# A change to a kernel

A Trainium2 kernel in raw Bass. Each change is traced through the code before it is run; then its result is given, and at the end why.

## The inputs

From the reference program:

~~~python
kernel_name = 'mk_gnn_resnorm_d4_gnn_r64_e3e996'
~~~

The reference program's inputs, by name, type and shape:

~~~text
x: float32 [100000, 16]
src: int32 [50000]
dst: int32 [50000]
edge_attr_16: float32 [50000, 16]
edge_type_8: int32 [50000]
L0_gnn_W_msg: float32 [16, 256]
L0_gnn_b_msg: float32 [256]
L0_gnn_W_attn: float32 [16, 256]
L0_gnn_b_attn: float32 [256]
L1_gnn_W_tp: float32 [16, 16, 16]
L1_gnn_weight: float32 [16, 16]
L1_gnn_bias: float32 [16]
L2_gnn_eps1: float32 []
L2_gnn_w1a: float32 [16, 16]
L2_gnn_b1a: float32 [16]
L2_gnn_w1b: float32 [16, 16]
L2_gnn_b1b: float32 [16]
L2_gnn_eps2: float32 []
L2_gnn_w2a: float32 [16, 16]
L2_gnn_b2a: float32 [16]
L2_gnn_w2b: float32 [16, 16]
L2_gnn_b2b: float32 [16]
L3_gnn_edge_emb: float32 [8, 256]
L3_gnn_w_ih: float32 [48, 16]
L3_gnn_w_hh: float32 [48, 16]
L3_gnn_b_ih: float32 [48]
L3_gnn_b_hh: float32 [48]
~~~

## The kernel

This version passes the check below. Parts that the changes do not touch are left out, as marked.

~~~python
from contextlib import ExitStack
import concourse.bass as bass
from concourse import mybir
FP32 = mybir.dt.float32
BF16 = mybir.dt.bfloat16
I32 = mybir.dt.int32
FP16 = mybir.dt.float16
ALU = mybir.AluOpType
ACT = mybir.ActivationFunctionType
AX = mybir.AxisListType.X
P = 128
F = 16
N_NODES = 100000
N_EDGES = 50000
TYPES = 8
SLOTS = 56
NODE_TILE = P * SLOTS
NODE_TILES = -(-N_NODES // NODE_TILE)
NP = NODE_TILES * NODE_TILE
PACK = P // F
PACKS = SLOTS // PACK
W = SLOTS * F
ET = 512
TILES = -(-N_EDGES // ET)
EP = TILES * ET
SUB = ET // P
CH = 2
PARTS = 3
GJ = 7
G = GJ * P
GROUPS = EP // G
COLS = EP // P
BLOCK = P * PACK
BLOCKS = NP // BLOCK
SG = 8
SLOT_GROUPS = -(-(COLS + BLOCKS - 1) // (2 * SG)) * 2
TILE_GROUPS = COLS // SG
QUEUE = 4
SQ = -(-SLOT_GROUPS * SG // P)
SN = SQ * P
DST_PASSES = 3
# ... lines 42 to 47 stand in the diff
C_ID, C_TRI, C_BLK, C_TRASH, C_IOTA, C_SELO = 0, 128, 128 + G, 136 + G, 136 + G + GJ, 144 + G + GJ
C_N = C_SELO + F
# ... lines 50 to 53 left out
def build_program(nc, x, ef, wlog, repcon, src_t, dst_t, next_t, src_row, dst_row, prev_row, type_row, first_row,
# ... lines 55 to 57 left out
    with ctx:
        def sb(name, shape, dt=FP32):
            return ctx.enter_context(nc.sbuf_tensor(name, shape, dt))
        def sem(name):
            return ctx.enter_context(nc.semaphore(name))
        def pair(name):
            return [sem(name + "0"), sem(name + "1")]
        def dram(name, shape, dt=FP32):
# ... lines 66 to 72 stand in the diff
        cst = sb("cst", [P, C_N])
        prm = sb("prm", [P, A_N])
        repsel = sb("repsel", [PARTS * F, CH * P], BF16)
        identb = sb("identb", [P, P], BF16)
        ident = cst[:, C_ID:C_ID + P]
        selo = cst[:, C_SELO:C_SELO + F]
        zero = sb("zero", [P, W])
        wl = sb("wl", [F + 1, 2 * CH * P])
        UNIT, N_UNITS, N_ACC = 1024, 20, -(-(BLOCKS + 1) * P // 1024)
# ... lines 82 to 87 stand in the diff
        unit = [arena[:, k * UNIT:(k + 1) * UNIT] for k in range(N_UNITS - 2)]
        spare = [arena[:, k * UNIT:(k + 1) * UNIT] for k in range(N_ACC, N_UNITS)]
        spare += [extra[:, k * UNIT:(k + 1) * UNIT] for k in range(8)]
        prep = [extra[:, k * COLS:(k + 1) * COLS] for k in range(11)]
        ka, kb, ko, kspare, vrow, vcnt = (prep[k].bitcast(I32) for k in range(6))
        kt, kd, kt2, vsum, ones = prep[6:11]
# ... lines 94 to 99 stand in the diff
        sl_t = sb("sl_t", [P, SQ])
        sl_b = sb("sl_b", [P, SQ])
# ... lines 102 to 105 left out
        sl_row = sb("sl_row", [3 * SQ, P], I32)
        offs = sb("offs", [1, 3 * SN], I32)
        picks = sb("picks", [1, SLOT_GROUPS, SG + 1], I32)
        relp = sb("relp", [P, SN])
        relj = sb("relj", [P, SN])
# ... lines 111 to 131 left out
        final = lambda t: by_half(t)[:, :, ET:ET + 1]
        at_mx = (N_UNITS - 2) * UNIT
# ... lines 134 to 150 stand in the diff
        yout = [sb(f"yout{b}", [P, W]) for b in range(2)]
        vv = sb("vv", [P, W])
        xm = sb("xm", [P, W])
        st = sb("st", [P, 6, SLOTS])
        wbk = [sb(f"wb{k}", [P, 4 * F * F]) for k in range(2)]
        bd = [sb(f"bd{k}", [P, P]) for k in range(4)]
        bdg = [sb(f"bdg{k}", [P, 4 * P]) for k in range(2)]
# ... lines 158 to 163 stand in the diff
        tmask = [sb(f"tmask{b}", [P, SG, TYPES]) for b in range(2)]
        oneh, placed, zt = ([spare[2 * k + b] for b in range(2)] for k in range(3))
        ztT = [spare[6], extra[:, COLS * F:COLS * F + UNIT]]
        sq = tile_of(0)
        rin = [edge_in[:, b * 2 * ET:b * 2 * ET + W] for b in range(2)]
# ... lines 169 to 174 left out
                          for k, a in enumerate((6, 7)))
        ps = [ctx.enter_context(nc.psum_tensor(f"ps{k}", [P, 1024], FP32)) for k in range(4)]
# ... lines 177 to 187 stand in the diff
        xT_ps, xT_sb, h_ps, h_sb, wa_ps, wm_ps = (sem(n) for n in ("xT_ps", "xT_sb", "h_ps", "h_sb", "wa_ps", "wm_ps"))
        e2_done, m_first, m_done, e1_done, w_done, r_done, p_first, q_first = (
            sem(n) for n in ("e2_done", "m_first", "m_done", "e1_done", "w_done", "r_done", "p_first", "q_first"))
        p_done, c_done, q_done, den_done, num_done, ln_done, inv_done, rat_done = (
            sem(n) for n in ("p_done", "c_done", "q_done", "den_done", "num_done", "ln_done", "inv_done", "rat_done"))
# ... lines 193 to 217 stand in the diff
        g_y, g_tps, g_tsb, g_hps, g_hsb, g_ops, g_o = (
            sem(n) for n in ("g_y", "g_tps", "g_tsb", "g_hps", "g_hsb", "g_ops", "g_o"))
# ... lines 220 to 223 left out
            return isinstance(i, int)
        def inside(i, c, n):
# ... lines 226 to 231 stand in the diff
            for t in range(first, loop_from):
                step(0, t)
            with eng.Fori(loop_from // 2, loop_to // 2) as i:
                step(i, 0)
                step(i, 1)
            for t in range(loop_to, last):
                step(0, t)
        NODE_HALF = NODE_TILES // 2
        def node_steps(eng, step, peeled=1):
# ... lines 241 to 250 left out
        def group_steps(eng, step):
            steps(eng, step, 0, 2, GROUPS - 2, GROUPS)
        def ntile(t):
            return bass.ds(t * NODE_TILE, NODE_TILE)
        def rows(table, i, c):
            return table[ntile(2 * i + c), :].rearrange("(g p j) f -> p g (j f)", g=PACKS, p=P)
        def tiled(buf):
            return buf.rearrange("p (g q) -> p g q", g=PACKS)
# ... lines 259 to 266 left out
        def multiply(eng, o, products, x_tile, g, k):
            s0 = g * PACK + 2 * k
            return eng.tensor_tensor(o.rearrange("p (s u w) -> p s u w", s=2, u=F),
                                     products.rearrange("p (s u w) -> p s u w", s=2, u=F),
# ... lines 271 to 277 stand in the diff
        loads_before = [sum(len(n) for n in node_loads[:k]) * NODE_HALF for k in range(NODE_PHASES + 1)]
        def node_count(ph, i, c):
# ... lines 280 to 285 left out
        def _(sp):
            def wait(sem_, value):
                sp.wait_ge(sem_, value)
                if not static(value):
                    sp.nop(nofuse=True)
# ... lines 291 to 302 left out
            sp.dma_start(srci[:, :], src_t).then_inc(src_in, 16)
            wait(zero_made, 1)
# ... lines 305 to 322 stand in the diff
                if later(i, c, 2):
                    wait(x_gathered, 32 * SUB * nth(i, c))
                sp.dma_start(xidx[:, :], src_t[:, bass.ds((2 * i + c) * SUB, 2 * SUB)]).then_inc(xidx_in, 16)
            def load_step(i, c):
# ... lines 327 to 336 left out
                if inside(i, c - 4, TILES):
                    b = c % 2
                    if later(i, c - 4, 2):
# ... lines 340 to 347 stand in the diff
            def node_stage(ph):
                def load_one(i, c, buf, table, done):
# ... lines 350 to 364 left out
                def step(i, c):
                    d = (c + 1) % 2
                    i1 = i + (c + 1) // 2
                    if ph >= 2 and inside(i, c + 3, NODE_TILES):
# ... lines 369 to 375 stand in the diff
                        load_late(i + 1, c)
# ... lines 377 to 381 left out
                    load(1, 0)
# ... lines 383 to 400 stand in the diff
                    wait(d_gathered[n % QUEUE], 16 * SG * (n // QUEUE + 1))
                    sp.nop(nofuse=True).then_inc(tiles_ready, 1)
                wait(acc_done, (ACC_ZEROS + SG * SLOT_GROUPS) * (k + 1))
# ... lines 404 to 418 stand in the diff
            for q in range(SQ):
                pool.indirect_dma_start(grow[:, q * P:(q + 1) * P].bitcast(I32), None,
                                        dst_row.rearrange("(t e) -> t e", e=P),
                                        bass.IndirectOffsetOnAxis(ap=sl_ti[:, q:q + 1], axis=0)).then_inc(v_rows, 16)
            def step(i, c):
                if c % 2:
                    gather(i, c + 3)
                if inside(i, c - 5, TILES):
                    b = (c - 5) % 2
                    pool.wait_ge(ft_sb, 2 * i + c - 5 + 1)
                    pool.wait_ge(fidx_in[b], 16 * (nth(i, c - 5) + 1))
                    pool.nop(nofuse=True)
                    for k in range(SUB):
                        pool.indirect_dma_start(ft_t, bass.IndirectOffsetOnAxis(ap=fidx[b][:, k:k + 1], axis=0),
                                                fts[b][:, k * F:(k + 1) * F], None).then_inc(ft_scattered[b], 16)
            def gather(i, c):
                if not inside(i, c, TILES):
                    return
                pool.wait_ge(xidx_in, 16 * (nth(i, c) + 1))
                if later(i, c, 2):
                    pool.wait_ge(split_done, 5 * nth(i, c))
                pool.nop(nofuse=True)
                for k in range(2 * SUB):
                    pool.indirect_dma_start(xg[:, k, :], None, x,
                                            bass.IndirectOffsetOnAxis(ap=xidx[:, k:k + 1], axis=0)
                                            ).then_inc(x_gathered, 16)
            gather(0, 0)
# ... lines 446 to 481 stand in the diff
                if k == 0:
                    pool.wait_ge(src_in, 16)
# ... lines 484 to 492 left out
            def bilinear(i, c):
                wait_loaded(pool, 1, i, c)
                for g in range(PACKS):
                    n = pack_count(i, c, g)
                    for k in range(1, 4):
                        pool.wait_ge(b_read[k], n + 1)
# ... lines 499 to 505 stand in the diff
        @block.scalar
        def _(act):
            def step(i, c):
# ... lines 509 to 566 left out
            def both(eng, body):
                with eng.Fori(0, NODE_HALF) as i:
# ... lines 569 to 583 stand in the diff
                need = act.alloc_register(f"need{k}")
# ... lines 585 to 717 left out
        def _(pe):
# ... lines 719 to 765 left out
            def transpose(i, c):
                if not inside(i, c, TILES):
                    return
                n = 2 * i + c
                pe.wait_ge(split_done, 5 * (nth(i, c) + 1))
                if later(i, c, 1):
                    pe.wait_ge(xT_sb, n)
                for k in range(SUB):
                    last = pe.matmul(ps[3][0:PARTS * F, k * P:(k + 1) * P],
                                     xp[:, c % 2 * SUB + k, :, :].rearrange("p a f -> p (a f)"), identb[:, :],
                                     start=True, stop=True)
                last.then_inc(xT_ps, 1)
            transpose(0, 0)
            softmax_steps(pe, step)
            def both(body):
                with pe.Fori(0, NODE_HALF) as i:
# ... lines 782 to 801 stand in the diff
                def turn(g):
# ... lines 803 to 820 left out
                def slots(i, c):
                    b = c % 2
                    pe.wait_ge(oneh_done, 2 * i + base + c + 1)
                    pe.wait_ge(placed_done, 2 * i + base + c + 1)
                    for h in range(2):
                        if later(i, c, 1) or k:
                            pe.wait_ge(acc_done, 2 * SG * i + SG * (base + c - 1) + SG // 2 * (h + 1)
                                       + ACC_ZEROS * (k + later(i, c, 1)))
                        for j in range(SG // 2 * h, SG // 2 * (h + 1)):
                            last = pe.matmul(ps[2][:, j * P:(j + 1) * P], oneh[b][:, j * P:(j + 1) * P],
                                             placed[b][:, j * P:(j + 1) * P], start=True, stop=True)
                        last.then_inc(slot_ps, 1)
# ... lines 833 to 843 left out
            def turn(i, c, g):
# ... lines 845 to 847 left out
                par_ = n_par(c, g)
                if g == 0:
# ... lines 850 to 857 stand in the diff
                    par_ = n_par(c, g)
# ... lines 859 to 909 left out
        def _(dve):
# ... lines 911 to 918 left out
            dve.wait_ge(keys_in, 32)
            dve.tensor_tensor(kd, ka, kb, ALU.is_equal).then_inc(k_same, 1)
# ... lines 921 to 944 stand in the diff
            dve.wait_ge(v_n, SQ)
            dve.tensor_scalar(sl_t[:, :], sl_n[:, :], -1.0, 0.0, ALU.add, ALU.max).then_inc(v_t, 1)
# ... lines 947 to 951 left out
            dve.tensor_scalar(sl_tab[:, 0:SQ], sl_b[:, :], float(BLOCKS), float(P), ALU.min, ALU.mult).then_inc(v_off, 1)
            dve.tensor_scalar(sl_tab[:, SQ:2 * SQ], sl_t[:, :], float(F), None, ALU.mult).then_inc(v_off, 1)
# ... lines 954 to 960 stand in the diff
            dve.wait_ge(v_turned, 1)
            dve.tensor_copy(sl_row[:, :], ps[3][0:3 * SQ, 0:P]).then_inc(row_made, 1)
            dve.wait_ge(v_b, 2)
            dve.wait_ge(v_rows, 16 * SQ)
            for q in range(SQ):
                at = slice(q * P, (q + 1) * P)
                dve.tensor_scalar(gint[:, at].bitcast(I32), grow[:, at].bitcast(I32), sl_base[:, q:q + 1], None,
                                  ALU.subtract).then_inc(v_rel, 1)
            dve.wait_ge(v_rel, SQ)
            dve.tensor_scalar(gj.bitcast(I32), gint.bitcast(I32), PACK - 1, None, ALU.bitwise_and).then_inc(v_rel, 1)
# ... lines 971 to 976 stand in the diff
            dve.tensor_copy(typ[:, :], ps[2][:, 0:COLS]).then_inc(slots_done, 1)
            dve.wait_ge(offs_in, 16)
# ... lines 979 to 984 stand in the diff
            blk = cst[:, C_BLK:C_BLK + PACK]
            bmask = blk.unsqueeze(2).broadcast_to((P, PACK, F))
# ... lines 987 to 1008 left out
            for j in range(PACK):
# ... lines 1010 to 1015 stand in the diff
                n = nth(i, c)
# ... lines 1017 to 1081 left out
            slots = lambda t: t.rearrange("p (k f) -> p k f", f=F)
            over = lambda t: t.unsqueeze(2).broadcast_to((P, SLOTS, F))
            def wait_yout(ph, i, c):
                if ph or later(i, c, 2):
                    dve.wait_ge(stored[c], i * 16 + 16 * NODE_HALF * ph)
# ... lines 1087 to 1124 stand in the diff
                                      ALU.subtract).then_inc(kdf_done, 1)
                    dve.wait_ge(eq_done, n + 1)
                    dve.wait_ge(kdf_done, n + 1)
                    dve.scalar_tensor_tensor(kmd[:, :], cnt[b][:, :], 1.5, kdf[:, :], ALU.is_gt,
# ... lines 1129 to 1137 stand in the diff
                iota = cst[:, C_IOTA:C_IOTA + TYPES].unsqueeze(1)
                by_slot = lambda t: t.rearrange("p (s q) -> p s q", s=SG)
                if k == 0:
                    dve.wait_ge(slots_done, 3)
                dve.memset(acc, 0.0).then_inc(acc_done, ACC_ZEROS)
                n_slots = SLOT_GROUPS * SG
# ... lines 1144 to 1150 stand in the diff
                        return
                    b = g % 2
# ... lines 1153 to 1191 left out
                def step(i, c):
                    place(i, c)
                    if typed:
                        place_types(c + 3)
                    one_hot(i, c + 1)
                    collect(i, c)
# ... lines 1198 to 1204 left out
                else:
                    steps(dve, step, 0, 2, SLOT_GROUPS - 2, SLOT_GROUPS)
            def first(i, c):
# ... lines 1208 to 1213 stand in the diff
                if not inside(i, c, NODE_TILES):
# ... lines 1215 to 1341 left out
    tiled = lambda w: np.tile(w, (PACK, 1))
# ... lines 1343 to 1365 left out
    ], axis=1)
# ... lines 1367 to 1374 left out
        "src_t": edge_tiles(src), "dst_t": edge_tiles(dst),
# ... lines 1376 to 1388 left out
~~~

## The check

Each version is built for the chip and then run in the instruction-level simulator with its race detector on. The run must end, and the outputs must be finite and agree with the reference within bounds. A version can fail by a data race, a semaphore race, a deadlock, NaN or inf, wrong values, a read of memory that it has not written, or a refusal by the build. The simulator fills memory that was never written with NaN and refuses most reads of bytes that still belong to an earlier tile. The race detector takes semaphore waits and drains, with what follows from them, as order. Queue order serves between TensorE's matmuls and transposes, except in the row-tile case below; on another engine it does not order a compute instruction's write after an earlier compute instruction's read, whatever the distance. It also counts as data races, when nothing orders them, two engines on one PSUM bank and 32-partition quadrant, reads included; two matmuls from different row tiles of one tiling mode into one bank and quadrant; and two Pool instructions in which different Q7 cores both read or both write the same 16 partitions, the cores being counted from each operand's start partition. A wait on an engine's compute instruction covers its earlier compute instructions. Most reads of SBUF or PSUM bytes last written under another tensor's name are refused, padding included.

## Change 1, to the kernel above

~~~diff
--- before.py
+++ after.py
@@ -42,6 +42,9 @@
 LOOP_FROM, LOOP_TO, DEPTH = 6, TILES - 4, 5
 CLEARS = (LOOP_TO - LOOP_FROM) // 2
 CLEAR_SLOTS = -(-(NP + G) // (CLEARS * P))
+TABLES = 2
+AHEAD = 13
+EXPAND_TO = SLOT_GROUPS - AHEAD - 1
 CLEAR_ROWS = CLEAR_SLOTS * P
 EPS = 1e-5
 FAR = -1e30
@@ -66,7 +69,8 @@
             return nc.dram_tensor(name, shape, dt).ap()
         x1_t, x2_t, h_t, x3_t = (dram(n, [NP, F]) for n in ("x1_t", "x2_t", "h_t", "x3_t"))
         ft_t = dram("ft_t", [NP + EP, F])
-        sums_all = dram("sums_all", [CLEARS * CLEAR_ROWS, F])
+        sums = [dram(f"sums{k}", [CLEARS * CLEAR_ROWS, F]) for k in range(TABLES)]
+        rel_t = dram("rel_t", [SN, P], BF16)
         slot_rows = dram("slot_rows", [3 * SQ, P], I32)
         far_row = dram("far_row", [EP + 1])
         ftidx_t = dram("ftidx_t", [P, COLS], I32)
@@ -82,6 +86,7 @@
         arena = sb("arena", [P, N_UNITS * UNIT + 4])
         extra = sb("extra", [P, 8 * UNIT])
         acc = arena[:, 0:(BLOCKS + 1) * P]
+        x1s = acc
         prm16 = arena[0:F, 0:F + F * P]
         repf = arena[0:PARTS * F, 3 * UNIT:3 * UNIT + CH * P]
         node_of = arena[:, 4 * UNIT:5 * UNIT]
@@ -94,6 +99,7 @@
         early = arena[:, 6 * UNIT:12 * UNIT]
         grow, gint, gj, growt, relp_s, relj_s, type_s = (early[:, k * SQ * P:(k + 1) * SQ * P] for k in range(7))
         kjunk = [early[:, 7 * SQ * P + k * COLS:7 * SQ * P + (k + 1) * COLS] for k in range(SQ)]
+        rel_b = early[:, 7 * SQ * P + SQ * COLS:7 * SQ * P + SQ * COLS + SQ * P // 2].bitcast(BF16)
         sl_i = sb("sl_i", [P, SQ], I32)
         sl_s = sb("sl_s", [P, SQ])
         sl_n = sb("sl_n", [P, SQ])
@@ -134,17 +140,12 @@
         mx = [arena[:, at_mx + b * (UNIT + 2):at_mx + (b + 1) * (UNIT + 2)].rearrange("p (h e) -> p h e", h=CH)
               for b in range(2)]
         fts = [sb(f"fts{b}", [P, SUB * F]) for b in range(2)]
-        gidx = [sb(f"gidx{b}", [P, GJ], I32) for b in range(2)]
-        krow = [unit[b][:, 0:G].bitcast(I32) for b in range(2)]
         kcol = [sb(f"kcol{b}", [P, GJ], I32) for b in range(2)]
         kcf = [sb(f"kcf{b}", [P, GJ]) for b in range(2)]
-        EQ0 = [P * (J * (J + 1) // 2) for J in range(GJ + 1)]
-        eqm = [extra[:, b * 4 * UNIT:b * 4 * UNIT + EQ0[GJ]] for b in range(2)]
         cnt = [sb(f"cnt{b}", [P, GJ]) for b in range(2)]
         kdf = sb("kdf", [P, GJ])
         kmd = sb("kmd", [P, GJ])
         sidx = [sb(f"sidx{b}", [P, GJ], I32) for b in range(2)]
-        yg = [sb(f"yg{b}", [P, GJ, F]) for b in range(2)]
         cmb = [sb(f"cmb{b}", [P, GJ, F]) for b in range(2)]
         xin = [sb(f"xin{b}", [P, W]) for b in range(2)]
         ain = [sb(f"ain{b}", [P, W]) for b in range(2)]
@@ -158,6 +159,13 @@
         bgate = sb("bgate", [P, 4, F])
         flat = lambda t: t.rearrange("p a b -> p (a b)")
         tile_of = lambda k: spare[k][:, 0:W]
+        krow = [t[:, 0:G].bitcast(I32) for t in ain]
+        eqm = [t[:, 0:G] for t in yout]
+        y_sum = extra[:, 0:COLS * F]
+        red = extra[:, COLS * F:COLS * F + SG * F]
+        turned_oneh, xblk = ([spare[2 * k + b] for b in range(2)] for k in range(2))
+        masked = spare[4]
+        rel_row = [spare[5 + b][:, 0:UNIT // 2].bitcast(BF16) for b in range(2)]
         dy = extra[:, 0:COLS * F].rearrange("p (t f) -> p t f", f=F)
         jmask = edge_in.bitcast(BF16)[:, 0:SLOT_GROUPS * SG * PACK]
         io_8 = sb("io_8", [P, P])
@@ -177,11 +185,10 @@
         ysl = [ps[3][:, 512 * b:512 * b + P] for b in range(2)]
         msg, io_p = ps[1][:, 0:P], ps[1][:, 512:512 + P]
         block = ctx.enter_context(nc.Block())
-        cst_in, keys_in, zero_made, first_made, spare_made = (
-            sem(n) for n in ("cst_in", "keys_in", "zero_made", "first_made", "spare_made"))
+        cst_in, keys_in, zero_made, first_made = (sem(n) for n in ("cst_in", "keys_in", "zero_made", "first_made"))
         ft_zero, sums_zero = sem("ft_zero"), sem("sums_zero")
-        k_same, k_far, k_d, k_m, k_idx = (sem(n) for n in ("k_same", "k_far", "k_d", "k_m", "k_idx"))
-        far_out, ftidx_out, next_in = sem("far_out"), sem("ftidx_out"), sem("next_in")
+        k_same, k_far, k_m, k_idx = (sem(n) for n in ("k_same", "k_far", "k_m", "k_idx"))
+        tables_out, next_in = sem("tables_out"), sem("next_in")
         w_tp, w_made, w_bias = sem("w_tp"), sem("w_made"), sem("w_bias")
         main_in, fidx_in = pair("main_in"), pair("fidx_in")
         xidx_in, x_gathered = sem("xidx_in"), sem("x_gathered")
@@ -193,25 +200,27 @@
         split_done, casts = sem("split_done"), sem("casts")
         ft_ps, ft_sb = sem("ft_ps"), sem("ft_sb")
         ft_scattered = pair("ft_scattered")
-        sum_in, y_gathered = pair("sum_in"), pair("y_gathered")
-        first_in, row_made, counted, v_shift, v_sum, v_ones, v_s, v_n, v_t, v_b, v_idx = (
-            sem(n) for n in ("first_in", "row_made", "counted", "v_shift", "v_sum", "v_ones", "v_s", "v_n", "v_t", "v_b", "v_idx"))
-        v_rows, v_rel, v_cast, v_turned, v_off, slots_done, rows_out, offs_in, src_in, type_in = (
-            sem(n) for n in ("v_rows", "v_rel", "v_cast", "v_turned", "v_off", "slots_done", "rows_out", "offs_in",
+        sum_in, rel_in, added = pair("sum_in"), pair("rel_in"), pair("added")
+        y_zero, blk_done, turned_done, expand_ps, masked_done, red_done, y_done_all = (
+            sem(n) for n in ("y_zero", "blk_done", "turned_done", "expand_ps", "masked_done", "red_done", "y_done_all"))
+        first_in, row_made, counted, v_shift, v_ones, v_n, v_t, v_b, v_idx = (
+            sem(n) for n in ("first_in", "row_made", "counted", "v_shift", "v_ones", "v_n", "v_t", "v_b", "v_idx"))
+        v_rows, v_rel, v_cast, v_turned, v_off, slots_done, offs_in, src_in, type_in = (
+            sem(n) for n in ("v_rows", "v_rel", "v_cast", "v_turned", "v_off", "slots_done", "offs_in",
                              "src_in", "type_in"))
         d_gathered = [sem(f"d_gathered{q}") for q in range(QUEUE)]
         picked, tiles_ready, io_done, mask_done, y_copied = (
             sem(n) for n in ("picked", "tiles_ready", "io_done", "mask_done", "y_copied"))
         oneh_done, placed_done, slot_ps, acc_done = (
             sem(n) for n in ("oneh_done", "placed_done", "slot_ps", "acc_done"))
-        kcf_done, eq_done, kdf_done, kmd_done, sidx_done, comb_ps, comb_sb, added = (
-            sem(n) for n in ("kcf_done", "eq_done", "kdf_done", "kmd_done", "sidx_done", "comb_ps", "comb_sb", "added"))
+        kcf_done, eq_done, kdf_done, kmd_done, sidx_done, comb_ps, comb_sb = (
+            sem(n) for n in ("kcf_done", "eq_done", "kdf_done", "kmd_done", "sidx_done", "comb_ps", "comb_sb"))
         tmask_done, zt_done, ztT_ps, ztT_sb, ym_ps, msg_done = (
             sem(n) for n in ("tmask_done", "zt_done", "ztT_ps", "ztT_sb", "ym_ps", "msg_done"))
         ACC_ZEROS = 1
         node_in, late_in, stored = pair("node_in"), pair("late_in"), pair("stored")
-        v_done, s_sum, s_xm, s_sq, s_vs, s_ve, s_sd, s_rs, y_done = (
-            sem(n) for n in ("v_done", "s_sum", "s_xm", "s_sq", "s_vs", "s_ve", "s_sd", "s_rs", "y_done"))
+        v_done, s_own, s_xm, s_sq, s_ve, s_sd, y_done = (
+            sem(n) for n in ("v_done", "s_own", "s_xm", "s_sq", "s_ve", "s_sd", "y_done"))
         b_tps, b_tsb, b_ps, b_pool, b_z, b_zb = (
             sem(n) for n in ("b_tps", "b_tsb", "b_ps", "b_pool", "b_z", "b_zb"))
         b_read = [sem(f"b_read{k}") for k in range(4)]
@@ -226,6 +235,10 @@
             return not static(i) or 0 <= 2 * i + c < n
         def later(i, c, least=0):
             return not static(i) or 2 * i + c >= least
+        def landed(k, i, c):
+            return i * GJ + (GJ * c + TABLES - 1 - k) // TABLES
+        def expand_steps(eng, step):
+            steps(eng, step, 0, 2, EXPAND_TO // 2 * 2, GROUPS)
         def nth(i, c):
             return i + c // 2
         def steps(eng, step, first, loop_from, loop_to, last):
@@ -271,7 +284,7 @@
                                      x_tile.rearrange("p (k f) -> p k f", f=F)[:, s0:s0 + 2, :].unsqueeze(3)
                                      .broadcast_to((P, 2, F, F)), ALU.mult)
         NODE_PHASES = 5
-        node_loads = [[(xin, x), (ain, ft_t)], [(xin, x1_t), (ain, sums_all)], [(xin, x2_t), (ain, None)],
+        node_loads = [[(xin, x), (ain, ft_t)], [(xin, x1_t), (ain, sums[0]), (rin, sums[1])], [(xin, x2_t), (ain, None)],
                       [(xin, h_t), (ain, None)], [(rin, x3_t), (ain, None)]]
         late_loads = {3: (rin, x2_t), 4: (xin, x3_t)}
         node_store = [x1_t, x2_t, h_t, x3_t, out]
@@ -305,18 +318,21 @@
             for t in range(NODE_TILES):
                 sp.dma_start(rows(ft_t, 0, t), tiled(zero[:, :])).then_inc(ft_zero, 16)
             wait(k_far, 1)
-            sp.dma_start(far_row[0:EP].rearrange("(p c) -> p c", p=P), kt).then_inc(far_out, 16)
-            sp.dma_start(far_row[EP:EP + 1].rearrange("(a n) -> a n", a=1), zero[0:1, 0:1]).then_inc(far_out, 16)
-            wait(far_out, 32)
+            sp.dma_start(far_row[0:EP].rearrange("(p c) -> p c", p=P), kt).then_inc(tables_out, 16)
+            sp.dma_start(far_row[EP:EP + 1].rearrange("(a n) -> a n", a=1), zero[0:1, 0:1]).then_inc(tables_out, 16)
+            wait(tables_out, 32)
             sp.dma_start(ka, dst_t).then_inc(next_in, 16)
             sp.dma_start(kb, next_t).then_inc(next_in, 16)
             wait(k_idx, 1)
-            sp.dma_start(ftidx_t, ko).then_inc(ftidx_out, 16)
-            wait(ftidx_out, 16)
+            sp.dma_start(ftidx_t, ko).then_inc(tables_out, 16)
+            wait(tables_out, 48)
             wait(row_made, 1)
-            sp.dma_start(slot_rows, sl_row[:, :]).then_inc(rows_out, 16)
-            wait(rows_out, 16)
+            sp.dma_start(slot_rows, sl_row[:, :]).then_inc(tables_out, 16)
+            wait(tables_out, 64)
             sp.dma_start(offs[:, :], slot_rows.rearrange("(b a) p -> b (a p)", b=1)).then_inc(offs_in, 16)
+            wait(v_cast, 4)
+            sp.dma_start(rel_t.rearrange("(q p) e -> p q e", p=P), rel_b.rearrange("p (q e) -> p q e", q=SQ)
+                         ).then_inc(tables_out, 16)
             def load_xidx(i, c):
                 if not inside(i, c, TILES):
                     return
@@ -340,8 +356,10 @@
                         wait(ft_scattered[b], 16 * SUB * nth(i, c - 4))
                     sp.dma_start(fidx[b][:, :], ftidx_t[:, bass.ds((2 * i + c - 4) * SUB, SUB)]).then_inc(fidx_in[b], 16)
                 if not static(i) and c == 0:
-                    sp.dma_start(sums_all[bass.ds((i - LOOP_FROM // 2) * CLEAR_ROWS, CLEAR_ROWS), :]
-                                 .rearrange("(p k) f -> p (k f)", p=P), zero[:, 0:CLEAR_SLOTS * F]).then_inc(sums_zero, 16)
+                    for k in range(TABLES):
+                        sp.dma_start(sums[k][bass.ds((i - LOOP_FROM // 2) * CLEAR_ROWS, CLEAR_ROWS), :]
+                                     .rearrange("(p k) f -> p (k f)", p=P), zero[:, 0:CLEAR_SLOTS * F]
+                                     ).then_inc(sums_zero, 16)
             load_xidx(0, 0)
             load_xidx(0, 2)
             softmax_steps(sp, load_step)
@@ -369,7 +387,8 @@
                         free(i1, d)
                         load(i1 + 1, d)
                     wait(y_done, node_count(ph, i, c) + 1)
-                    sp.dma_start(rows(node_store[ph], i, c), tiled(yout[c][:, :])).then_inc(stored[c], 16)
+                    made = yout[c][:, :] if ph else x1s[:, bass.ds((2 * i + c) * W, W)]
+                    sp.dma_start(rows(node_store[ph], i, c), tiled(made)).then_inc(stored[c], 16)
                     if inside(i, c + 2, NODE_TILES):
                         if ph < 2:
                             load(i + 1, c)
@@ -383,18 +402,35 @@
                 node_steps(sp, step, peeled=2)
                 for c in range(2):
                     wait(stored[c], 16 * NODE_HALF * (ph + 1))
-            def sum_by_source(gather_row, key_t, key_row):
-                def step(i, c):
+            def sum_by_source(key_t, key_row):
+                def load_keys(i, c):
+                    if not inside(i, c, GROUPS):
+                        return
                     b = c % 2
                     if later(i, c, 2):
-                        wait(y_gathered[b], 16 * GJ * nth(i, c))
                         wait(sidx_done, 2 * i + c - 1)
                     cols = bass.ds((2 * i + c) * GJ, GJ)
-                    sp.dma_start(gidx[b][:, :], gather_row[:, cols]).then_inc(sum_in[b], 16)
                     sp.dma_start(kcol[b][:, :], key_t[:, cols]).then_inc(sum_in[b], 16)
                     sp.dma_start(krow[b], key_row[bass.ds((2 * i + c) * G, G)].rearrange("(a n) -> a n", a=1)
                                  .broadcast_to((P, G))).then_inc(sum_in[b], 16)
-                group_steps(sp, step)
+                def load_rel(i, c):
+                    if not inside(i, c, SLOT_GROUPS):
+                        return
+                    if later(i, c, 2):
+                        wait(turned_done, 2 * i + c - 1)
+                    sp.dma_start(rel_row[c % 2], rel_t[bass.ds((2 * i + c) * SG, SG), :]
+                                 .rearrange("(a s) e -> a (s e)", a=1).broadcast_to((P, SG * P))
+                                 ).then_inc(rel_in[c % 2], 16)
+                def step(i, c):
+                    load_rel(i, c + AHEAD + 2)
+                    load_keys(i, c + 2)
+                load_rel(0, 0)
+                load_rel(0, 1)
+                load_keys(0, 0)
+                load_keys(0, 1)
+                for n in range(2, AHEAD + 2):
+                    load_rel(0, n)
+                expand_steps(sp, step)
             def sum_by_destination(k):
                 for g in range(TILE_GROUPS):
                     n = TILE_GROUPS * k + g
@@ -404,15 +440,16 @@
             for b in range(2):
                 wait(ft_scattered[b], 16 * SUB * TILES // 2)
             node_stage(0)
-            sum_by_source(dst_t, src_t, src_row)
-            wait(added, 16 * GJ * GROUPS)
+            sum_by_source(src_t, src_row)
+            for k in range(TABLES):
+                wait(added[k], 16 * GJ * GROUPS // TABLES)
             node_stage(1)
             for k in range(DST_PASSES):
                 sum_by_destination(k)
                 node_stage(k + 2)
         @block.gpsimd
         def _(pool):
-            pool.iota(kspare, pattern=[[P, COLS]], base=NP, channel_multiplier=1).then_inc(spare_made, 1)
+            pool.iota(kspare, pattern=[[P, COLS]], base=NP, channel_multiplier=1).then_inc(counted, 1)
             pool.iota(vcnt, pattern=[[1, COLS]], base=0, channel_multiplier=0).then_inc(counted, 1)
             pool.iota(sl_i[:, :], pattern=[[P, SQ]], base=0, channel_multiplier=1).then_inc(counted, 1)
             pool.wait_ge(v_idx, 1)
@@ -446,36 +483,21 @@
             gather(0, 2)
             pool.wait_ge(ft_zero, 16 * NODE_TILES)
             softmax_steps(pool, step)
-            def sum_by_source(table):
-                for b in range(2):
-                    pool.wait_ge(stored[b], 16 * NODE_HALF)
-                def gather(i, c):
-                    if not inside(i, c, GROUPS):
-                        return
-                    b = c % 2
-                    pool.wait_ge(sum_in[b], 48 * (nth(i, c) + 1))
-                    if later(i, c, 2):
-                        pool.wait_ge(comb_ps, 2 * i + c - 1)
-                    pool.nop(nofuse=True)
+            pool.memset(y_sum, 0.0).then_inc(y_zero, 1)
+            pool.memset(x1s[:, BLOCKS * P:(BLOCKS + 1) * P], 0.0).then_inc(y_zero, 1)
+            def sum_by_source():
+                pool.wait_ge(sums_zero, 16 * CLEARS * TABLES)
+                for n in range(GROUPS):
+                    pool.wait_ge(comb_sb, n + 1)
+                    pool.wait_ge(sidx_done, n + 1)
                     for j in range(GJ):
-                        pool.indirect_dma_start(yg[b][:, j, :], None, table,
-                                                bass.IndirectOffsetOnAxis(ap=gidx[b][:, j:j + 1], axis=0)
-                                                ).then_inc(y_gathered[b], 16)
-                def step(i, c):
-                    gather(i, c + 2)
-                    b = c % 2
-                    pool.wait_ge(comb_sb, 2 * i + c + 1)
-                    pool.wait_ge(sidx_done, 2 * i + c + 1)
-                    if later(i, c, 1):
-                        pool.wait_ge(added, 16 * GJ * (2 * i + c))
-                    pool.nop(nofuse=True)
-                    for j in range(GJ):
-                        pool.indirect_dma_start(sums_all, bass.IndirectOffsetOnAxis(ap=sidx[b][:, j:j + 1], axis=0),
-                                                cmb[b][:, j, :], None, compute_op=ALU.add).then_inc(added, 16)
-                gather(0, 0)
-                gather(0, 1)
-                pool.wait_ge(sums_zero, 16 * CLEARS)
-                group_steps(pool, step)
+                        t = n * GJ + j
+                        if t >= TABLES:
+                            pool.wait_ge(added[t % TABLES], 16 * (t // TABLES))
+                        pool.indirect_dma_start(sums[t % TABLES],
+                                                bass.IndirectOffsetOnAxis(ap=sidx[n % 2][:, j:j + 1], axis=0),
+                                                cmb[n % 2][:, j, :], None, compute_op=ALU.add
+                                                ).then_inc(added[t % TABLES], 16)
             def sum_by_destination(k, table):
                 for b in range(2):
                     pool.wait_ge(stored[b], 16 * NODE_HALF * (k + 2))
@@ -499,7 +521,7 @@
                         if has_packs_before(i, c, g):
                             pool.wait_ge(b_z, 4 * (n - 1) + k + 1)
                         multiply(pool, pool_prod[k - 1], raw[k - 1], xin[c][:, :], g, k).then_inc(b_pool, 1)
-            sum_by_source(x1_t)
+            sum_by_source()
             node_steps(pool, bilinear)
             for k, table in enumerate((x2_t, h_t, x3_t)):
                 sum_by_destination(k, table)
@@ -569,15 +591,34 @@
                     body(i, 0)
                     body(i, 1)
             def sum_by_source():
+                def copy_blocks(i, c):
+                    if not inside(i, c, SLOT_GROUPS):
+                        return
+                    b = c % 2
+                    _, at = nc.values_load_multi_w_load_instructions(
+                        offs[0:1, bass.ds((2 * i + c) * SG, SG)], engines=[mybir.EngineType.Activation], min_val=0,
+                        max_val=BLOCKS * P,
+                        skip_runtime_bounds_check_because="the offsets are clipped where they are made")
+                    if later(i, c, 2):
+                        act.wait_ge(expand_ps, 2 * i + c - 1)
+                    for j in range(SG):
+                        last = act.activation(xblk[b][:, j * P:(j + 1) * P], x1s[:, bass.ds(at[j], P)], ACT.Copy)
+                    last.then_inc(blk_done, 1)
                 def step(i, c):
                     b = c % 2
                     n = 2 * i + c
+                    copy_blocks(i, c + AHEAD + 2)
                     act.wait_ge(comb_ps, n + 1)
                     if later(i, c, 2):
-                        act.wait_ge(added, 16 * GJ * (n - 1))
+                        for k in range(TABLES):
+                            act.wait_ge(added[k], 16 * landed(k, i, c - 1))
                     act.activation(cmb[b][:, :, :].rearrange("p a b -> p (a b)"),
                                    ps[3][:, 512 * b:512 * b + GJ * F], ACT.Copy).then_inc(comb_sb, 1)
-                group_steps(act, step)
+                act.wait_ge(y_done, NODE_TILES)
+                act.wait_ge(y_zero, 2)
+                for n in range(AHEAD + 2):
+                    copy_blocks(0, n)
+                expand_steps(act, step)
             def sum_by_destination(k):
                 base = SLOT_GROUPS * k
                 typed = k == DST_PASSES - 1
@@ -782,20 +823,32 @@
                     body(i, 0)
                     body(i, 1)
             def sum_by_source():
-                def step(i, c):
-                    b = c % 2
-                    n = 2 * i + c
-                    pe.wait_ge(y_gathered[b], 16 * GJ * (nth(i, c) + 1))
+                def expand(n):
+                    if n >= SLOT_GROUPS:
+                        return
+                    b = n % 2
+                    pe.wait_ge(turned_done, n + 1)
+                    pe.wait_ge(blk_done, n + 1)
+                    if n >= 2:
+                        pe.wait_ge(masked_done, n - 1)
+                    for j in range(SG):
+                        last = pe.matmul(ps[b][:, j * P:(j + 1) * P], turned_oneh[b][:, j * P:(j + 1) * P],
+                                         xblk[b][:, j * P:(j + 1) * P], start=True, stop=True)
+                    last.then_inc(expand_ps, 1)
+                for n in range(AHEAD + 1):
+                    expand(n)
+                for n in range(GROUPS):
+                    b = n % 2
+                    expand(n + AHEAD + 1)
                     pe.wait_ge(eq_done, n + 1)
-                    if later(i, c, 2):
+                    pe.wait_ge(y_done_all, min(GJ * (n + 1) + BLOCKS, SLOT_GROUPS * SG))
+                    if n >= 2:
                         pe.wait_ge(comb_sb, n - 1)
                     for t in range(GJ):
-                        for j in range(t, GJ):
-                            last = pe.matmul(ps[3][:, 512 * b + t * F:512 * b + (t + 1) * F],
-                                             eqm[b][:, EQ0[j] + t * P:EQ0[j] + (t + 1) * P], yg[b][:, j, :],
-                                             start=j == t, stop=j == GJ - 1)
+                        at = (n * GJ + t) * F
+                        last = pe.matmul(ps[3][:, 512 * b + t * F:512 * b + (t + 1) * F],
+                                         eqm[b][:, t * P:(t + 1) * P], y_sum[:, at:at + F], start=True, stop=True)
                     last.then_inc(comb_ps, 1)
-                group_steps(pe, step)
             def sum_by_destination(k):
                 base = SLOT_GROUPS * k
                 typed = k == DST_PASSES - 1
@@ -850,8 +903,10 @@
                     wait_loaded(pe, 1, i, c)
                 if has_packs_before(i, c, g, 2):
                     pe.wait_ge(b_tsb, n - 1)
-                pe.transpose(ps[0][:, 512 * par_:512 * par_ + P], ain[c % 2][:, g * P:(g + 1) * P],
-                             ident).then_inc(b_tps, 1)
+                pe.matmul(ps[0][:, 512 * par_:512 * par_ + P], ain[c % 2][:, g * P:(g + 1) * P], ident,
+                          start=True, stop=False)
+                pe.matmul(ps[0][:, 512 * par_:512 * par_ + P], rin[c % 2][:, g * P:(g + 1) * P], ident,
+                          start=False, stop=True).then_inc(b_tps, 1)
             def bilinear(i, c):
                 for g in range(PACKS):
                     n = pack_count(i, c, g)
@@ -921,24 +976,21 @@
             dve.wait_ge(k_same, 1)
             dve.tensor_scalar(kt, kd, -1.0, -FAR, ALU.add, ALU.mult).then_inc(k_far, 1)
             dve.wait_ge(next_in, 32)
-            dve.wait_ge(spare_made, 1)
+            dve.wait_ge(counted, 3)
             dve.tensor_tensor(kd, ka, kb, ALU.is_equal).then_inc(k_same, 1)
-            dve.tensor_tensor(kt2, kspare, ka, ALU.subtract).then_inc(k_d, 1)
-            dve.wait_ge(k_same, 2)
-            dve.wait_ge(k_d, 1)
+            dve.tensor_tensor(kt2, kspare, ka, ALU.subtract).then_inc(k_same, 1)
+            dve.wait_ge(k_same, 3)
             dve.tensor_tensor(kt2, kt2, kd, ALU.mult).then_inc(k_m, 1)
             dve.wait_ge(k_m, 1)
             dve.tensor_tensor(ko, kt2, ka, ALU.add).then_inc(k_idx, 1)
             dve.wait_ge(first_in, 16)
-            dve.wait_ge(counted, 2)
             dve.memset(ones, 1.0).then_inc(v_ones, 1)
-            dve.tensor_copy(sl_s[:, :], sl_i[:, :]).then_inc(v_s, 1)
+            dve.tensor_copy(sl_s[:, :], sl_i[:, :]).then_inc(v_ones, 1)
             dve.tensor_scalar(vrow, vrow, BLOCK.bit_length() - 1, None, ALU.logical_shift_right).then_inc(v_shift, 1)
             dve.wait_ge(v_shift, 1)
-            dve.tensor_tensor(vsum, vrow, vcnt, ALU.add).then_inc(v_sum, 1)
-            dve.wait_ge(v_sum, 1)
-            dve.wait_ge(v_ones, 1)
-            dve.wait_ge(v_s, 1)
+            dve.tensor_tensor(vsum, vrow, vcnt, ALU.add).then_inc(v_shift, 1)
+            dve.wait_ge(v_shift, 2)
+            dve.wait_ge(v_ones, 2)
             for q in range(SQ):
                 dve.scalar_tensor_tensor(kjunk[q], vsum, sl_s[:, q:q + 1], ones, ALU.is_le, ALU.mult,
                                          accum_out=sl_n[:, q:q + 1]).then_inc(v_n, 1)
@@ -954,7 +1006,7 @@
             dve.wait_ge(v_idx, 1)
             dve.tensor_scalar(sl_gi[:, :], sl_ti[:, :], SG.bit_length() - 1, None,
                               ALU.logical_shift_right).then_inc(v_shift, 1)
-            dve.wait_ge(v_shift, 2)
+            dve.wait_ge(v_shift, 3)
             dve.tensor_scalar(sl_tab[:, 2 * SQ:3 * SQ], sl_gi[:, :], 1.0, None, ALU.add).then_inc(v_off, 1)
             dve.wait_ge(type_in, 16 * SQ)
             dve.tensor_copy(type_s[0:TILES, :], growt[0:TILES, :].bitcast(I32)).then_inc(v_cast, 1)
@@ -971,6 +1023,8 @@
             dve.wait_ge(v_rel, SQ + 1)
             dve.tensor_copy(relj_s, gj.bitcast(I32)).then_inc(v_cast, 1)
             dve.tensor_tensor(relp_s, gint.bitcast(I32), gj.bitcast(I32), ALU.subtract).then_inc(v_cast, 1)
+            dve.wait_ge(v_cast, 3)
+            dve.tensor_scalar(rel_b, relp_s, 1.0 / PACK, None, ALU.mult).then_inc(v_cast, 1)
             dve.wait_ge(v_turned, 2)
             dve.tensor_copy(relp[:, :], ps[1][:, 0:SN]).then_inc(slots_done, 1)
             dve.tensor_copy(relj[:, :], ps[1][:, 512:512 + SN]).then_inc(slots_done, 1)
@@ -979,6 +1033,7 @@
             groups_of = lambda a: offs[:, a * SN:a * SN + SLOT_GROUPS * SG].rearrange("a (g j) -> a g j", j=SG)
             dve.tensor_copy(picks[:, :, 0:SG], groups_of(1)).then_inc(picked, 1)
             dve.tensor_copy(picks[:, :, SG:SG + 1], groups_of(2)[:, :, SG - 1:SG]).then_inc(picked, 1)
+            dve.wait_ge(v_cast, 4)
             for t in (uu[0], qq, dd[0], dd[1]):
                 dve.memset(lead(t), 0.0).then_inc(first_made, 1)
             dve.wait_ge(first_made, 6)
@@ -1010,6 +1065,7 @@
                 o = wbk[j // 4][:, (j % 4) * 256:(j % 4 + 1) * 256]
                 dve.tensor_scalar(o, ps[0][:, 0:256], blk[:, j:j + 1], None, ALU.mult).then_inc(w_made, 1)
             dve.wait_ge(w_bias, WEIGHTS_MADE)
+            dve.wait_ge(tables_out, 80)
             def split(i, c):
                 if not inside(i, c, TILES):
                     return
@@ -1087,38 +1143,80 @@
             def norm(ph, n_norm, i, c, v, between=()):
                 n = NODE_TILES * n_norm + 2 * i + c
                 dve.wait_ge(v_done, n + 1)
-                dve.tensor_reduce(st[:, 0, :], slots(v), AX, ALU.add).then_inc(s_sum, 1)
-                dve.wait_ge(s_sum, n + 1)
+                dve.tensor_reduce(st[:, 0, :], slots(v), AX, ALU.add).then_inc(s_own, 1)
+                dve.wait_ge(s_own, 3 * n + 1)
                 dve.scalar_tensor_tensor(slots(xm[:, :]), over(st[:, 0, :]), -1.0 / F, slots(v),
                                          ALU.mult, ALU.add).then_inc(s_xm, 1)
                 if between:
                     between[0]()
                 dve.wait_ge(s_sq, n + 1)
-                dve.tensor_reduce(st[:, 1, :], slots(sq[:, :]), AX, ALU.add).then_inc(s_vs, 1)
-                dve.wait_ge(s_vs, n + 1)
+                dve.tensor_reduce(st[:, 1, :], slots(sq[:, :]), AX, ALU.add).then_inc(s_own, 1)
+                dve.wait_ge(s_own, 3 * n + 2)
                 dve.tensor_scalar(st[:, 2, :], st[:, 1, :], 1.0 / F, EPS, ALU.mult, ALU.add).then_inc(s_ve, 1)
                 if between:
                     between[1]()
                 dve.wait_ge(s_sd, n + 1)
-                dve.reciprocal(st[:, 3, :], st[:, 3, :]).then_inc(s_rs, 1)
-                dve.wait_ge(s_rs, n + 1)
-                wait_yout(ph, i, c)
-                dve.tensor_tensor(slots(yout[c][:, :]), slots(xm[:, :]), over(st[:, 3, :]),
+                dve.reciprocal(st[:, 3, :], st[:, 3, :]).then_inc(s_own, 1)
+                dve.wait_ge(s_own, 3 * n + 3)
+                if ph:
+                    wait_yout(ph, i, c)
+                made = yout[c][:, :] if ph else x1s[:, bass.ds((2 * i + c) * W, W)]
+                dve.tensor_tensor(slots(made), slots(xm[:, :]), over(st[:, 3, :]),
                                   ALU.mult).then_inc(y_done, 1)
             def sum_by_source():
-                tri = cst[:, C_TRI:C_TRI + G]
-                def step(i, c):
+                tri = cst[:, C_TRI + G - P:C_TRI + G]
+                def turned_one_hot(i, c):
+                    if not inside(i, c, SLOT_GROUPS):
+                        return
+                    b = c % 2
+                    dve.wait_ge(rel_in[b], 16 * (nth(i, c) + 1))
+                    if later(i, c, 2):
+                        dve.wait_ge(expand_ps, 2 * i + c - 1)
+                    dve.tensor_scalar(turned_oneh[b], rel_row[b], sl_s[:, 0:1], None,
+                                      ALU.is_equal).then_inc(turned_done, 1)
+                def expand(i, c):
+                    if not inside(i, c, SLOT_GROUPS):
+                        return
+                    turned_one_hot(i, c + 1)
                     b = c % 2
                     n = 2 * i + c
-                    dve.wait_ge(sum_in[b], 48 * (nth(i, c) + 1))
+                    dve.wait_ge(expand_ps, n + 1)
+                    if later(i, c, 1):
+                        dve.wait_ge(red_done, n)
+                    dve.tensor_tensor(
+                        masked.rearrange("p (s j f) -> p s j f", s=SG, f=F),
+                        ps[b][:, :].rearrange("p (s j f) -> p s j f", s=SG, f=F),
+                        jmask[:, bass.ds(n * SG * PACK, SG * PACK)].rearrange("p (s j) -> p s j", s=SG)
+                        .unsqueeze(3).broadcast_to((P, SG, PACK, F)), ALU.mult).then_inc(masked_done, 1)
+                    dve.wait_ge(masked_done, n + 1)
+                    if later(i, c, 1):
+                        dve.wait_ge(y_done_all, SG * n)
+                    dve.tensor_reduce(red.rearrange("p (s f) -> p s f", s=SG),
+                                      masked.rearrange("p (s j f) -> p s f j", s=SG, f=F), AX, ALU.add
+                                      ).then_inc(red_done, 1)
+                    _, at = nc.values_load_multi_w_load_instructions(
+                        picks[0:1, bass.ds(n, 1), 0:SG].rearrange("a g j -> a (g j)"),
+                        engines=[mybir.EngineType.DVE], min_val=0, max_val=(COLS - 1) * F,
+                        skip_runtime_bounds_check_because="the tiles are clipped where they are made")
+                    dve.wait_ge(red_done, n + 1)
+                    for j in range(SG):
+                        if j or later(i, c, 1):
+                            dve.wait_ge(y_done_all, SG * n + j)
+                        o = y_sum[:, bass.ds(at[j], F)]
+                        dve.tensor_tensor(o, o, red[:, j * F:(j + 1) * F], ALU.add).then_inc(y_done_all, 1)
+                def keys(i, c):
+                    if not inside(i, c, GROUPS):
+                        return
+                    b = c % 2
+                    n = 2 * i + c
+                    dve.wait_ge(sum_in[b], 32 * (nth(i, c) + 1))
                     dve.tensor_copy(kcf[b][:, :], kcol[b][:, :]).then_inc(kcf_done, 1)
                     dve.wait_ge(kcf_done, n + 1)
                     if later(i, c, 2):
                         dve.wait_ge(comb_ps, n - 1)
                     for j in range(GJ):
-                        w = P * (j + 1)
-                        last = dve.scalar_tensor_tensor(eqm[b][:, EQ0[j]:EQ0[j] + w], krow[b][:, 0:w],
-                                                        kcf[b][:, j:j + 1], tri[:, G - w:G], ALU.is_equal, ALU.mult,
+                        last = dve.scalar_tensor_tensor(eqm[b][:, j * P:(j + 1) * P], krow[b][:, j * P:(j + 1) * P],
+                                                        kcf[b][:, j:j + 1], tri, ALU.is_equal, ALU.mult,
                                                         accum_out=cnt[b][:, j:j + 1])
                     last.then_inc(eq_done, 1)
                     dve.tensor_tensor(kdf[:, :], cst[:, C_TRASH:C_TRASH + GJ], kcf[b][:, :],
@@ -1129,9 +1227,19 @@
                                              ALU.mult).then_inc(kmd_done, 1)
                     dve.wait_ge(kmd_done, n + 1)
                     if later(i, c, 2):
-                        dve.wait_ge(added, 16 * GJ * (n - 1))
+                        for k in range(TABLES):
+                            dve.wait_ge(added[k], 16 * landed(k, i, c - 1))
                     dve.tensor_tensor(sidx[b][:, :], kmd[:, :], kcf[b][:, :], ALU.add).then_inc(sidx_done, 1)
-                group_steps(dve, step)
+                def step(i, c):
+                    expand(i, c + AHEAD)
+                    keys(i, c + 1)
+                turned_one_hot(0, 0)
+                dve.wait_ge(y_zero, 2)
+                dve.wait_ge(mask_done, 1)
+                for n in range(AHEAD):
+                    expand(0, n)
+                keys(0, 0)
+                expand_steps(dve, step)
             def sum_by_destination(k):
                 base = SLOT_GROUPS * k
                 typed = k == DST_PASSES - 1
@@ -1144,7 +1252,7 @@
                 dve.tensor_tensor(jmask.rearrange("p (s j) -> p s j", j=PACK), iota.broadcast_to((P, n_slots, PACK)),
                                   relj[:, 0:n_slots].unsqueeze(2).broadcast_to((P, n_slots, PACK)),
                                   ALU.is_equal).then_inc(mask_done, 1)
-                dve.wait_ge(mask_done, k + 1)
+                dve.wait_ge(mask_done, k + 2)
                 dve.wait_ge(io_done, k + 1)
                 def place_types(g):
                     if g >= TILE_GROUPS:
@@ -1208,6 +1316,12 @@
                 wait_loaded(dve, 0, i, c)
                 dve.tensor_tensor(vv[:, :], xin[c][:, :], ain[c][:, :], ALU.add).then_inc(v_done, 1)
                 norm(0, 0, i, c, vv[:, :])
+            dve.wait_ge(slots_done, 3)
+            slot_count = SLOT_GROUPS * SG
+            dve.tensor_tensor(jmask.rearrange("p (s j) -> p s j", j=PACK),
+                              cst[:, C_IOTA:C_IOTA + TYPES].unsqueeze(1).broadcast_to((P, slot_count, PACK)),
+                              relj[:, 0:slot_count].unsqueeze(2).broadcast_to((P, slot_count, PACK)),
+                              ALU.is_equal).then_inc(mask_done, 1)
             node_steps(dve, first)
             sum_by_source()
             def first_pair(i, c, g):
~~~

### Trace

1. The diff, in order.
- Constants: TABLES=2, AHEAD=13, EXPAND_TO.
- DRAM: `sums[0..1]` replace `sums_all`; `rel_t` [SN,128] bf16 is new.
- `x1s` aliases `acc`; `rel_b` lies in `early`; `gidx`, `yg`, `EQ0` and the old `krow` and `eqm` go.
- `krow` moves to `ain`, `eqm` to `yout`; `y_sum` and `red` lie in `extra`; `turned_oneh`, `xblk`, `masked` and `rel_row` are `spare[0..6]`.
- Semaphores are merged (`tables_out`, `counted`, `k_same`, `v_ones`, `v_shift`, `s_own`) or added (`rel_in`, `added` pair, `blk_done`, `turned_done`, `expand_ps`, `masked_done`, `red_done`, `y_done_all`, `y_zero`).
- `landed` and `expand_steps` are new; phase 1 loads a third buffer, `rin`, from `sums[1]`.
- SP: table stores, two clears, phase 0 store from `x1s`, `load_keys`, `load_rel`.
- Pool: two memsets, scatters alternating between tables.
- ACT: `copy_blocks`. PE: `expand`, one matmul per tile in ps[3], two-matmul turn in ps[0].
- DVE: `rel_b`, early `jmask`, `turned_one_hot`, `expand`, `keys`, `mask_done` k+2.

2. Sizes. N_NODES=100000 gives NODE_TILES=14 and NP=100352. TILES=98, EP=50176, G=896, GROUPS=56, COLS=392, BLOCKS=98. SLOT_GROUPS=ceil(489/16)*2=62, SQ=4, SN=512. EXPAND_TO=62-13-1=48. `steps(eng, step, 0, 2, 48, 56)` runs t=0,1 static, `Fori(1, 24)` for t=2..47, then t=48..55 static.

3. Merged counters. `counted` gets three Pool increments and DVE waits for 3. `v_shift` is 1 (shift), 2 (sum), 3 (sl_gi); the waits match. `k_same` is 1, then 2 and 3, awaited at 3. `tables_out` climbs 32, 48, 64, 80, each wait coming before the next DMA, so no increment can stand in for another. `s_own` takes three per norm, awaited at 3n+1, 3n+2, 3n+3. These close.

4. `rel_b` and `rel_t`. `rel_b` holds relp/8. Matching values are 0..127, exact in bf16; values of 128 or more round to 128 or more, so none becomes a false match. DVE waits `v_cast` 4 before the memsets and `tables_out` 80 before the softmax reuses `early`. `load_rel` comes after `y_done` waits on SP, which follow that DVE wait.

5. Expansion arithmetic. Node row g*1024+p*8+j sits in `x1s` at partition p, columns g*128+j*16+f. `turned_oneh[p,e]` as the stationary operand gives out[e, jf] = x1s[p_e, jf]; `jmask` keeps the edge's j, and the reduction over j goes to `red`, then to `y_sum` at the tile's columns. Block 98, the clip target, is zeroed by Pool and awaited through `y_zero` 2.

6. Is `y_sum` complete when PE reads it? PE waits min(7(n+1)+98, 496). Tile 7n+6 ends by slot 7n+6+97, so the count suffices. At n=55 the value is 490, while slots 490..495 may still add to tile 391. PE also waits `eq_done` 56, from `keys` 55 in DVE step 54; group 61 was expanded in step 48. The wait on that later DVE instruction covers the additions, so this closes.

7. Scatter tables. t=n*7+j alternates. `landed(k,i,c-1)` with c=0 gives 7i-3 and 7i-4, which sum to 14i-7=7(n-1), the right prefix. Each scatter waits for its table's previous one, so no two accumulates into one table overlap. Totals are 16*196 per table, matching 16*7*56/2. Duplicates inside one 128-edge tile go to trash rows through `cnt` above 1.5; duplicates in other tiles get separate scatters. The Trainium skill's DMA page demands unique indices per scatter and a wait between accumulates; both hold.

8. Deadlock. DVE step n: `expand(n+13)` needs `expand_ps` n+14, made in PE step n-1. That PE expansion needs `turned_done` n+14 (DVE step n-1) and `blk_done` n+14 (ACT step n-2). `keys(n+1)` needs `comb_ps` n, PE step n-1. ACT's `copy_blocks(n+15)` needs `expand_ps` n+14, again PE step n-1. SP's `load_rel(n+15)` needs `turned_done` n+14, DVE step n-1. At n=0, PE needs `y_done_all` 105; the prologue gives 104 and step 0 adds 8. No cycle.

9. Aliases. `krow` in `ain` is loaded after phase 0's stores, hence after the reads of `ain`. `yout` is idle in phase 0. `rin` loads over `jmask` only after both `added` totals, which follow every expansion. In the turn, two matmuls with start then stop accumulate into one bank, which TensorE queue order serves. How `wait_loaded` counts the third buffer is in left-out lines.

10. Loop bounds for the look-ahead calls. Inside the `Fori`, `inside` is always true because `i` is not static. DVE reaches 47+14=61, in range. SP calls `load_rel(i, c + AHEAD + 2)` and ACT calls `copy_blocks(i, c + AHEAD + 2)`: at i=23, c=1 both reach 46+16=62, one past the last group, 61. EXPAND_TO leaves room for a look-ahead of 14, not 15.

11. ACT at 62. It reads `offs` slots 496..503 of 512, loaded, with clipped offsets, and writes `xblk[0]` after `expand_ps` 61, so after group 60 was read. `blk_done` ends at 63 and nobody needs it exact. Later waits on ACT instructions cover the copy. Harmless.

12. SP at 62. `rel_t` rows 496..503 exist and are written. The DMA starts after `turned_done` 61 and writes `rel_row[0]`=`spare[5]`, adding 16 to `rel_in[0]` for a total of 16*32. The only wait on it is `dve.wait_ge(rel_in[b], 16 * (nth(i, c) + 1))`, highest for group 60 at 16*31. No engine waits for the last DMA.

13. Who touches `spare[5]` afterwards? `zt` is `[spare[4], spare[5]]`, a tensor of the typed destination pass. Does a later DMA's completion on SP cover this one? The Trainium skill's DMA page says completion is not FIFO per issuing engine and only the full semaphore count shows landing. So the write into `spare[5]` is unordered with the later `zt[1]` write, whatever the time between them. The printed lines hold no drain that would order it.

14. Weighing. Arithmetic, tables and waits hold otherwise; values should come out right because the stray DMA lands long before reuse. The forecast is a data race: group 62's unawaited `rel_row[0]` load against the next use of `spare[5]`. It is structural on every schedule. The residual doubt is whether the left-out lines hold a covering wait.

Verdict before the run: it fails with a data race (chance of passing: 22 in 100).

### Result

The version passed the check.

## Why change 1 passed

A near version failed with a data race:

~~~text
RaceCondition: Single-core race (core 0)
WRITE(arena) without proper synchronization with prior op READ(arena) which is DVE instruction #38, but this WRITE is only synchronized with DVE instructions through #37.
Prior Instruction I-19536 : DVE TensorScalarPtr wait:S[v_cast]>=3 out=[dt.bfloat16@arena_set+22592:[[40968, 128], [1, 512]]] in=[dt.float32@arena_set+8192:[[20484, 128], [1, 512]], 0.125] op0=AluOpType.mult reverse0=False op1=AluOpType.bypass reverse1=False apply_transpose=False is_tensor_scalar_addr=False is_scalar_tensor_tensor=False is_tensor_tensor_scan=False negate_second_output=False  update:S[v_cast]++1
[cut]
~~~

From that version to this one:

~~~diff
--- before.py
+++ after.py
@@ -1034,4 +1034,5 @@
             dve.tensor_copy(picks[:, :, 0:SG], groups_of(1)).then_inc(picked, 1)
             dve.tensor_copy(picks[:, :, SG:SG + 1], groups_of(2)[:, :, SG - 1:SG]).then_inc(picked, 1)
+            dve.wait_ge(v_cast, 4)
             for t in (uu[0], qq, dd[0], dd[1]):
                 dve.memset(lead(t), 0.0).then_inc(first_made, 1)
~~~

The easiest place to break was the reuse of `early`. `rel_b` and its source `relp_s` lie in `arena`, and the new `dve.tensor_scalar(rel_b, relp_s, 1.0 / PACK, ...)` reads `relp_s` late. Soon after it come the `dve.memset(lead(t), 0.0)` instructions for the softmax buffers, on the same engine.

The check's statement decides this: outside TensorE, queue order does not order a compute instruction's write after an earlier compute instruction's read. The near version lacks only `dve.wait_ge(v_cast, 4)` before those memsets. Its message names I-19536, which waits `v_cast` >= 3, multiplies by 0.125 and reads `arena` from 8192. That offset is 6*1024 + 4*512, the start of `relp_s`. The writer is ordered only through DVE #37, one short of that read, #38. The writer is not named; it is likely one of the memsets, since the places `lead` gives are left out. The multiply makes the fourth `v_cast` increment, so the added wait covers its read.

The overrun in `load_rel` is real but also ordered. Group 62 writes `spare[5]`, and the phase 1 loads issued later on SP are awaited before phase 1 uses it again, as `prod`. Whether the detector follows that path exactly is not shown. The pass settles nothing about a chip.

The trace in hindsight. Step 13 went wrong. Steps 10 to 12 count the stray load correctly: `load_rel(i, c + AHEAD + 2)` reaches group 62, and no `rel_in` wait needs it. Step 13 then took "completion is not FIFO" as the whole rule and said no printed line orders the write.

The Trainium skill's DMA page also says the semaphore increment is a strongly ordered write, which lands after every earlier write of that SDMA engine, across queues. A later DMA on fewer engines says nothing about the engines it does not use. The phase 1 stores, `rows(node_store[ph], i, c)`, put 128 partitions outermost, so by that page they use all 16 engines. SP waits `stored[c]` at `16 * NODE_HALF * (ph + 1)`, and Pool waits `16 * NODE_HALF * (k + 2)`. Both precede the typed pass that uses `zt`. The check's text also says a wait on an engine's compute instruction covers its earlier compute instructions.

The passing version still has this overrun.

Step 4 names the `v_cast` 4 wait but never says which read it protects; that was the live hazard. The step 14 phrase "structural on every schedule" falls with step 13.

To carry over. When a load is issued past the last group and its own semaphore goes unawaited, look for a later awaited DMA of the same queue that uses all 16 engines before calling its write unordered. When a new read is added to a reused buffer, find the wait that covers that read before the next write, even on the same VectorE queue.
